# A change to a kernel

A Trainium2 kernel in raw Bass. Each change is traced through the code before it is run; then its result is given, and at the end why.

## The inputs

The reference program's inputs, by name, type and shape:

~~~text
x: float32 [8, 128, 128]
ctx_1024: float32 [8, 128, 128]
mask_Bx1xSxS2_if1: int32 [8, 1, 128, 128]
mask_BxSx1_ff1: float32 [8, 128, 1]
L0_xattn_Wv: float32 [128, 128]
L0_xattn_bv: float32 [128]
L0_xattn_Wk: float32 [128, 128]
L0_xattn_bk: float32 [128]
L0_xattn_Wq: float32 [128, 128]
L0_xattn_bq: float32 [128]
L0_xattn_Wo: float32 [128, 128]
L0_xattn_bo: float32 [128]
L0_xattn_rel_emb: float32 [128, 128]
L0_ffn_clip_x: float32 [1]
L0_ffn_clip_down: float32 [1]
L0_ffn_w_gate: float32 [352, 128]
L0_ffn_w_up: float32 [352, 128]
L0_ffn_w_down: float32 [128, 352]
L1_xattn_wq_w: float32 [128, 128]
L1_xattn_wq_b: float32 [128]
L1_xattn_wk_w: float32 [128, 128]
L1_xattn_wk_b: float32 [128]
L1_xattn_wv_w: float32 [128, 128]
L1_xattn_wv_b: float32 [128]
L1_xattn_wo_w: float32 [128, 128]
L1_xattn_wo_b: float32 [128]
L1_ffn_wqkv: float32 [2, 128, 1536]
L1_ffn_q_scale: float32 [2, 64]
L1_ffn_k_scale: float32 [2, 64]
L1_ffn_wo: float32 [2, 512, 128]
L1_ffn_ln_g: float32 [2, 128]
L1_ffn_ln_b: float32 [2, 128]
L1_ffn_w1: float32 [2, 128, 682]
L1_ffn_b1: float32 [2, 682]
L1_ffn_w2: float32 [2, 341, 128]
L1_ffn_b2: float32 [2, 128]
~~~

## The kernel

This version passes the check below. Parts that the changes do not touch are left out, as marked.

~~~python
from contextlib import ExitStack
import numpy as np
import concourse.bass as bass
from concourse import mybir
F32 = mybir.dt.float32
BF16 = mybir.dt.bfloat16
I32 = mybir.dt.int32
I8 = mybir.dt.int8
ALU = mybir.AluOpType
ACT = mybir.ActivationFunctionType
AX = mybir.AxisListType
P = 128
NB = 8
T = NB * P
H, D = 16, 8
G, HG = 2, 8
LH, LD = 8, 64
FT0 = (128, 128, 96)
I0 = sum(FT0)
FT1 = (128, 128, 85)
HID = sum(FT1)
# ... lines 22 to 27 stand in the diff
QMAX = 127.0
SOFT = 1.0 / float(np.sqrt(np.float32(D)))
C_IDENT, C_SHIFT, C_BAND, C_ROWMASK, C_ROT, C_BANDX, C_END = 0, 128, 256, 384, 392, 648, 648 + 128
A_WQ, A_WK, A_WV, A_WO, A_BV, A_BO, A_BQK, A_REL, A_AM, A_END = 0, 256, 512, 640, 768, 896, 1024, 1028, 1028 + 512, 1548
B_WQ, B_WK, B_WV, B_WO, B_BV, B_BO, B_BQK, B_END = 0, 128, 256, 384, 512, 640, 768, 770
Q_WG, Q_WU, Q_WD, Q_CLIP, Q_END = 0, 384, 768, 1120, 1122
F_QKV, F_WO, F_W1, F_W2, F_B1, F_B2, F_LN, F_SC, F_END = 0, 1536, 2048, 2730, 3114, 3120, 3248, 3250, 3250 + 128
def cross_attention_pack(wq, wk, wv, wo, bq, bk, bv, bo, rel=None, am=None):
    twice = lambda w: np.stack([w.reshape(P, G, 64)] * 2, 2).reshape(P, 256)
    col = lambda b: np.concatenate([b.reshape(G, 64).T] * 2, 0)
    row = lambda b: np.broadcast_to(b, (P, P))
    parts = [twice(wq), twice(wk), wv, wo, row(bv), row(bo), col(bq), col(bk)]
    if rel is not None:
        at = np.clip(np.clip(np.arange(256) - 127, -64, 64) + 64, 0, 127)
        ext = rel[at].T.reshape(G, 64, 256)
        parts += [np.concatenate([ext[g], ext[g]], 0) for g in range(G)] + [am]
    return np.ascontiguousarray(np.concatenate(parts, 1))
def second_attention_pack(wq, wk, wv, wo, bq, bk, bv, bo):
    row = lambda b: np.broadcast_to(b, (P, P))
    return np.ascontiguousarray(np.concatenate([wq, wk, wv, wo, row(bv), row(bo), bq[:, None], bk[:, None]], 1))
def constants():
    c = np.zeros((P, C_END), np.float32)
# ... lines 50 to 67 left out
def build(nc, x_d, ctxT_d, maskT_d, const_d, l0_d, ffn0_d, l1_d, f_d, out_d):
    with ExitStack() as stack:
# ... lines 70 to 72 left out
        def sem(name):
            if name not in sems:
                sems[name] = stack.enter_context(nc.semaphore(name))
            return sems[name]
        X = sb("X", [NB, P])
# ... lines 78 to 86 left out
        ident_b = sb("ident_b", [P], BF16)
# ... lines 88 to 91 left out
        st3 = sb("st3", [3, G, T], BF16)
        stU, stW, stX = (st3[:, k, :, :] for k in range(3))
        rel3 = sb("rel3", [3, G, 256], BF16)
# ... lines 95 to 98 left out
        RSIZE = RING * 2 * NB * QC * HG
        ring = blk16[:, 0:RSIZE].rearrange("p (r b n q h) -> p r b n q h", r=RING, b=2, n=NB, q=QC)
        part1 = blk16[:, RSIZE:RSIZE + 2 * T].rearrange("p (b t) -> p b t", b=2)
        pairs = blk16[:, RSIZE + 2 * T:RSIZE + 2 * T + RING * 2 * NB * QC * 2]\
            .rearrange("p (r b n q o) -> p r (b n) q o", r=RING, b=2, n=NB, q=QC)
        full = sb("full", [2 * G, T])
        rest = sb("rest", [T])
        St = sb("St", [2, 512])
        PT = sb("PT", [HG * NB * P])
        mneg = sb("mneg", [2, 4], BF16)
        O = sb("O", [NB, P])
        OT = sb("OT", [NB, P])
        high_b = O[:, 0:4, :].rearrange("p n q -> p (n q)").bitcast(BF16)
        maskT = OT[:, :, :].rearrange("p n q -> p (n q)").bitcast(I32)
# ... lines 113 to 120 left out
        w_x1 = rest[:, 0:B_END]
# ... lines 122 to 128 left out
        wtmp = full[:, 2, 0:I0 // 4].bitcast(I8)
# ... lines 130 to 133 left out
        gmax = sb("gmax", [2])
        asc = sb("asc", [2])
        ainv = sb("ainv", [2])
        hmax = sb("hmax", [6])
        sdrow = sb("sdrow", [P])
        m1 = sb("m1", [2, HG])
        lneg = sb("lneg", [2, LH])
        tabs = sb("tabs", [2, 2, 2, LD])
        ss = sb("ss", [2 * LH])
        ss_floor = sb("ss_floor", [2 * LH, 2])
        lss = sb("lss", [2 * LH])
        lr0 = sb("lr0", [2 * LH])
        lnt = sb("lnt", [2, 2 * LH])
        lr = sb("lr", [2 * LH])
        lsum = sb("lsum", [2, LH])
        lrec = sb("lrec", [LH])
        def view(base, at, *shape):
            size = int(np.prod(shape))
            names = "abcd"[:len(shape)]
            v = base[:, at:at + size]
            return v if len(shape) == 1 else v.rearrange(f"p ({' '.join(names)}) -> p {' '.join(names)}",
                                                         **dict(zip(names, shape)))
# ... lines 156 to 163 stand in the diff
        xq = view(big, 4608, 512).bitcast(BF16)
        silu = view(big, 5120, 2, 512)
        int8 = view(big, 5120, 768).bitcast(I8).rearrange("p (u c) -> p u c", u=6)
        S1 = view(big, 0, 2, T)
        P1 = view(big, 2048, 2, T)
        HG_ = view(big, 4096, 3, T)
        gelu = view(big, 7168, 4, 256)
        blkf = blk[:, :, :, :, :].rearrange("p a b c d -> p (a b c d)").bitcast(F32)
        OA = full[:, 3, :].rearrange("p (j c) -> p j c", j=2)
        OU = full[:, 3, 0:512].rearrange("p (j c) -> p j c", j=2)
        PA = (view(blkf, 4096, HG, NB, P), view(big, 0, HG, NB, P))
        VPAD = view(blkf, 0, D + 1 + 2 * NB * H * (D + 1))
        kblk = view(blkf, 4096, HG, NB, P)
        R = view(blkf, 0, 2, T)
        SQ = view(blkf, 4096, T)
        T2 = view(blkf, 5120, T)
        QT = view(blkf, 6144, 2, 4, P)
        KT = view(blkf, 7168, 2, 4, P)
        VL = view(blkf, 9216, 3, LH, LD)
        LOT = full[:, 0, 0:512].rearrange("p (a b) -> p a b", a=4)
        hT = full[:, 1, :].rearrange("p (n t) -> p n t", n=NB)
        def one_query_twice(c):
            g, q = c // NCH, (c % NCH) * QC
            src = (part, part1)[g][:, :, :].rearrange("p b (n t o) -> p (b n) t o", n=NB, o=1)
            return src[:, :, q:q + QC, :].to_broadcast([P, 2 * NB, QC, 2])
        block = stack.enter_context(nc.Block())
        @block.sync
        def _(sp):
            sp.dma_start(X[:, :, :], x_d).then_inc(sem("x_in"), 16)
            sp.dma_start(ctxT[:, :], ctxT_d).then_inc(sem("ctx_in"), 16)
            sp.dma_start(w_x[:, :], l0_d).then_inc(sem("l0_in"), 16)
            sp.dma_start(const[:, :], const_d).then_inc(sem("const_in"), 16)
            sp.dma_start(maskT, maskT_d).then_inc(sem("mask_in"), 16)
# ... lines 197 to 204 stand in the diff
            sp.wait_ge(sem("stored"), 48)
        @block.tensor
        def _(pe):
            mm, tr = nc.tensor.matmul, nc.tensor.transpose
            def add(out, l, r, start=False):
                return mm(out, l, r, start=start, stop=False, skip_group_check=True)
            def transpose_norm(k, lo=0, hi=NB):
                for n in range(lo, hi):
                    pe.wait_ge(sem("y"), NB * k + n + 1)
                    i = tr(ps[:, 6 + n // 4, (n % 4) * P:(n % 4 + 1) * P], Y[:, n, :], ident)
                    if n % 4 == 3:
                        i.then_inc(sem("yT_ps"), 1)
            def project(wx, w, src, g, which):
                for c in range(2):
                    i = mm(ps[:, 2 * which + c, :], wx[:, w + P * g:w + P * (g + 1)],
                           src[:, 512 * c:512 * (c + 1)], start=True, stop=True)
                i.then_inc(sem("proj_ps"), 1)
            def second_keys(c):
                i = mm(ps[:, c, :], w_x1[:, B_WK:B_WK + P], ctxT[:, 512 * c:512 * (c + 1)], start=True, stop=True)
                if c == 1:
                    i.then_inc(sem("proj_ps"), 1)
            def values(c, bank, w):
                for n in range(4 * c, 4 * c + 4):
                    i = mm(ps[:, bank, (n % 4) * P:(n % 4 + 1) * P], ctxT[:, P * n:P * (n + 1)],
                           w, start=(n % 4 == 0), stop=True, skip_group_check=True)
                i.then_inc(sem("v_ps"), 1)
            def turn_first_o(h):
                pe.wait_ge(sem("o_norm"), 3 + h)
                for n in range(4 * h, 4 * h + 4):
                    i = tr(ps[:, h, (n % 4) * P:(n % 4 + 1) * P], O[:, n, :], ident)
                i.then_inc(sem("oT_ps"), 1)
            def project_first_o(h):
                pe.wait_ge(sem("oT"), 1 + h)
                for n in range(4 * h, 4 * h + 4):
                    i = mm(ps[:, 2 + h, (n % 4) * P:(n % 4 + 1) * P], OT[:, n, :], w_x[:, A_WO:A_WO + P],
                           start=(n % 4 == 0), stop=True, skip_group_check=True)
                i.then_inc(sem("wo_ps"), 1)
            def turn_second_o(h):
# ... lines 243 to 245 left out
                for n in range(4 * h, 4 * h + 4):
                    i = tr(ps[:, 7, (n % 4) * P:(n % 4 + 1) * P], O[:, n, :], ident)
                i.then_inc(sem("oT_ps"), 1)
            def project_second_o(h):
                pe.wait_ge(sem("oT"), 3 + h)
                for n in range(4 * h, 4 * h + 4):
                    i = mm(ps[:, 7, (n % 4) * P:(n % 4 + 1) * P], OT[:, n, :], w_x1[:, B_WO:B_WO + P],
                           start=(n % 4 == 0), stop=True, skip_group_check=True)
                i.then_inc(sem("wo_ps"), 1)
            pe.wait_ge(sem("ctx_in"), 16)
            pe.wait_ge(sem("l0_in"), 16)
            project(w_x, A_WK, ctxT, 0, 0)
            pe.wait_ge(sem("const_in"), 16)
            transpose_norm(0)
            pe.wait_ge(sem("yT"), 2)
            project(w_x, A_WQ, YT, 0, 1)
            project(w_x, A_WK, ctxT, 1, 2)
            pe.wait_ge(sem("proj"), 2)
            pe.wait_ge(sem("query_rest"), 1)
            project(w_x, A_WQ, YT, 1, 1)
            for c in range(2):
# ... lines 267 to 274 stand in the diff
                elif c == 2:
# ... lines 276 to 283 stand in the diff
                    for st, b in ((stU, 0), (stW, 0), (stX, 1)):
                        add(bank[:, n, :, :], st[:, g, P * n:P * (n + 1)], ring[:, c % RING, b, n, :, :])
                for i in range(QC):
                    off = 127 - (q + i)
# ... lines 288 to 306 stand in the diff
                if n == 0:
                    pe.wait_ge(sem("expd"), NCH * (g + 1))
                if n == 0 and g == 0:
                    pe.wait_ge(sem("v"), 1)
                    pe.wait_ge(sem("value_ones"), 1)
                if n % 4 == 0 and g == 1:
                    pe.wait_ge(sem("o_norm"), n // 4 + 1)
                for h in range(HG):
                    r = 32 * (h // 2)
                    at = (D + 1) * (1 + 2 * (H * n + HG * g + h) - h % 2)
                    i = mm(ps[r:r + 2 * (D + 1), 6 + n // 4, P * (n % 4):P * (n % 4 + 1)], VP0[:, at:at + 2 * (D + 1)],
                           PA[g][:, h, n, :], start=(n % 4 == 0 and h % 2 == 0), stop=True, skip_group_check=True)
                if n % 4 == 3:
                    i.then_inc(sem("o_ps"), 1)
            def turn_outputs_back(g, c):
                pe.wait_ge(sem("oa_taken"), 2 * g + c + 1)
                for k in range(4):
                    i = tr(ps[:, 6 + c, P * k:P * (k + 1)], OA[:, c, P * k:P * (k + 1)], ident)
# ... lines 325 to 341 stand in the diff
                    turn_outputs_back(1, 0)
            turn_first_o(0)
            turn_outputs_back(1, 1)
            project_first_o(0)
            for m in range(2):
                for t, r in enumerate(FT0):
                    pe.wait_ge(sem("wq"), 3 * m + t + 1)
                    i = tr(ps[:, 4, 192 * m + 64 * t:192 * m + 64 * t + r // 2].bitcast(BF16),
                           wq_i[0:r, m, t, :], ident_b[0:r, 0:r])
            i.then_inc(sem("wqT_ps"), 1)
            pe.wait_ge(sem("wq"), 7)
            for t, r in enumerate(FT0):
                tr(ps[0:r, 5, 64 * t:64 * (t + 1)].bitcast(BF16),
                   wd_i[:, P * t:P * t + r], ident_b[:, :])
            mm(ps[:, 5, 192:192 + P], wsc[:, 6:7].to_broadcast([P, P]), ident, start=True, stop=True).then_inc(sem("wqT_ps"), 1)
            turn_first_o(1)
            project_first_o(1)
            pe.wait_ge(sem("l1_in"), 16)
            second_keys(0)
            second_keys(1)
            transpose_norm(1, 0, 4)
            def unread(n, bank):
                for k in range(n):
                    mm(ps[:, bank, :], ident_b[:, :], rel3[:, 0, :, :].rearrange("p g c -> p (g c)"), start=True, stop=True)
# ... lines 366 to 373 left out
            values(0, 4, w_x1[:, B_WV:B_WV + P])
            pe.wait_ge(sem("yT"), 4)
            pe.wait_ge(sem("proj"), 5)
# ... lines 377 to 388 left out
            values(1, 1, w_x1[:, B_WV:B_WV + P])
# ... lines 390 to 402 left out
            def queries1(h):
                for n in range(4 * h, 4 * h + 4):
                    pe.wait_ge(sem("y"), 2 * NB + n + 1)
                    i = tr(ps[:, 6 + h, (n % 4) * P:(n % 4 + 1) * P], Y[:, n, :], ident)
# ... lines 407 to 411 left out
                mm(ps[:, 4 + h, :], w_x1[:, B_WQ:B_WQ + P], YT[:, 512 * h:512 * (h + 1)], start=True, stop=True)\
                    .then_inc(sem("proj_ps"), 1)
            def scores1(n, c):
                if n == 0:
                    pe.wait_ge(sem("proj"), 6)
# ... lines 417 to 420 left out
                if n == 4:
                    pe.wait_ge(sem("proj"), 7)
                for g in range(G):
                    r = 64 * g
                    i = mm(ps[:, 2 * c + g, :].rearrange("p (h k) -> p h k", h=4),
                           full[r:r + 64, 2, P * n:P * (n + 1)], kblk[r:r + 64, 4 * c:4 * c + 4, n, :],
                           start=True, stop=True)
                i.then_inc(sem("scores1"), 1)
            def turn1(u):
                pe.wait_ge(sem("exp1"), u + 1)
                if u == 0:
                    pe.wait_ge(sem("proj"), 7)
                for c in range(2):
                    if u >= 1:
                        pe.wait_ge(sem("pt1"), 2 * (u - 1) + c + 1)
                    for j in range(4):
                        i = tr(ps[:, 4 + c, P * j:P * (j + 1)], S1[:, u % 2, P * (4 * c + j):P * (4 * c + j + 1)], ident)
                    i.then_inc(sem("turned1"), 1)
# ... lines 439 to 446 left out
                        pe.wait_ge(sem("pt1"), 2 * u + h // 4 + 1)
# ... lines 448 to 451 left out
            def turn_back(n):
# ... lines 453 to 457 left out
                for k in range(G):
                    i = tr(ps[:, 7, P * k:P * (k + 1)], OU[:, n % 2, P * k:P * (k + 1)], ident)
                i.then_inc(sem("o_back"), 1)
            def turn_first_z():
                pe.wait_ge(sem("res_added"), 5)
                for n in range(4):
                    pe.wait_ge(sem("z_in"), n + 1)
                    i = tr(ps[:, 7, n * P:(n + 1) * P], Z[:, n, :], ident)
                i.then_inc(sem("zT_ps"), 1)
            def turn_second_z():
                pe.wait_ge(sem("lexp"), 4)
                for n in range(4, NB):
                    pe.wait_ge(sem("z_in"), n + 1)
                    i = tr(ps[:, 4, (n % 4) * P:(n % 4 + 1) * P], Z[:, n, :], ident)
                i.then_inc(sem("zT_ps"), 1)
            def turn_next_z(i, q):
# ... lines 474 to 476 left out
                for n in range(2):
                    t = tr(ps[:, 4, P * n:P * (n + 1)], Z[:, 2 * j + n, :], ident)
                t.then_inc(sem("zT_ps"), 1)
            hidden_done = [0]
            def qkv(i, lo=0, hi=3):
                l, n = divmod(i, NB)
                pe.wait_ge(sem("zT"), n // 4 + 1 if l == 0 else 3 + n // 2)
                if i == 0:
                    pe.wait_ge(sem("less_max"), G * NB - 1 if hi == 2 else G * NB)
# ... lines 486 to 494 left out
            def turn_qk(i):
# ... lines 496 to 498 left out
                elif i >= 2:
# ... lines 500 to 502 left out
                for c in range(2):
                    for j in range(4):
                        t = tr(ps[:, 5 + c, P * j:P * (j + 1)], R[:, i % 2, P * (4 * c + j):P * (4 * c + j + 1)], ident)
                t.then_inc(sem("qkT_ps"), 1)
            def score_band(i):
                if i >= 1:
                    pe.wait_ge(sem("lexp"), 2 * i)
                for c in range(2):
                    for s in range(2):
                        d, r = 64 * s, 64 * ((s + c) % 2)
                        add(ps[d:d + 64, 3 + c, :], ident_b[r:r + 64, r:r + 64],
# ... lines 514 to 517 left out
            def score_heads(i):
                pe.wait_ge(sem("kT"), i + 1)
                for h in range(LH):
                    d, j = 64 * (h % 2), h // 2
                    m = add(ps[:, 3 + h % 2, P * j:P * (j + 1)], QT[d:d + 64, i % 2, j, :], KT[d:d + 64, i % 2, j, :])
# ... lines 523 to 533 left out
            def turn_p(i):
                if i + 1 < 2 * NB:
                    pe.wait_ge(sem("kT"), i + 2)
                for c in range(2):
                    pe.wait_ge(sem("p_norm"), 2 * i + c + 1)
                    for j in range(4):
                        t = tr(ps[:, 5 + c, P * j:P * (j + 1)], S1[:, i % 2, P * (4 * c + j):P * (4 * c + j + 1)], ident)
# ... lines 541 to 558 left out
            def turn_norm(i, q):
                j = q % 4
                pe.wait_ge(sem("lexp"), 2 * i + 1 if i < 2 * NB else 4 * NB)
                for n in range(2):
                    pe.wait_ge(sem("y"), 3 * NB + 2 * q + n + 1)
                    t = tr(ps[:, 3, P * n:P * (n + 1)], Y[:, 2 * j + n, :], ident)
# ... lines 565 to 735 left out
        def _(dve):
            v = nc.vector
            done = [0]
            def step(i):
                i.then_inc(sem("dve_steps"), 1)
                done[0] += 1
# ... lines 742 to 748 left out
            def moments(k, src, lo, hi):
                for n in range(lo, hi):
                    step(v.bn_stats(stats[:, n, :], src[:, n, :]))
                settle()
                for n in range(lo, hi):
                    step(v.bn_aggr(mv[:, n, 0:2], stats[:, n, :]))
                settle()
                v.tensor_reduce(ve[:, lo:hi], mv[:, lo:hi, 1:3], AX.X, ALU.add).then_inc(sem("ln_var"), 1)
            def normalise(k, src, dst, name, lo, hi):
                dve.wait_ge(sem("ln_var"), k + 1)
                dve.wait_ge(sem("ln_root"), k + 1)
                newton(ve[:, lo:hi], r0[:, lo:hi], nt[:, :, lo:hi], rstd[:, lo:hi])
                for n in range(lo, hi):
                    v.tensor_scalar(dst[:, n, :], src[:, n, :], mv[:, n, 0:1], rstd[:, n:n + 1],
                                    ALU.subtract, ALU.mult).then_inc(sem(name), 1)
            def newton(x, r, tmp, out):
                step(v.tensor_tensor(tmp[:, 0, :], r, r, ALU.mult))
                settle()
                step(v.scalar_tensor_tensor(tmp[:, 1, :], tmp[:, 0, :], -0.5, x, ALU.mult, ALU.mult))
                settle()
                step(v.scalar_tensor_tensor(out, tmp[:, 1, :], 1.5, r, ALU.add, ALU.mult))
# ... lines 770 to 794 stand in the diff
                    settle()
                else:
                    dve.wait_ge(sem("pairs"), c - RING + 2)
                src = pairs[:, c % RING].rearrange("p m q (x o) -> p (m q) x o", x=1)
                keep = keep_b[:, :].rearrange("p (m x o) -> p m x o", m=1, o=2)
                v.tensor_tensor(ring[:, c % RING].rearrange("p b n q (x o) -> p (b n q) x o", o=2),
                                src.to_broadcast([P, 2 * NB * QC, HG // 2, 2]),
                                keep.to_broadcast([P, 2 * NB * QC, HG // 2, 2]),
                                ALU.mult).then_inc(sem("ring"), 1)
            def take_values(a, c):
                dve.wait_ge(sem("v_ps"), 2 * a + c + 1)
                rows = (VP0, VPAD)[a][:, D + 1:].rearrange("p (n h d) -> p n h d", n=NB, h=H)
                i = v.tensor_tensor(rows[:, 4 * c:4 * c + 4, :, 0:D],
                                    ps[:, ((6, 7), (4, 1))[a][c], :].rearrange("p (n h d) -> p n h d", n=4, h=H),
                                    (w_x[:, A_BV:A_BV + P], w_x1[:, B_BV:B_BV + P])[a].rearrange("p (o h d) -> p o h d", o=1, h=H)
                                    .to_broadcast([P, 4, H, D]), ALU.add)
                if c == 1:
                    i.then_inc(sem("v"), 1)
                elif a == 1:
                    i.then_inc(sem("v_half"), 1)
                else:
                    step(i)
            def divide(g, c):
                dve.wait_ge(sem("oa_back"), 2 * g + c + 1)
                o = ps[:, 6 + c, :].rearrange("p (x r) -> p x r", r=32)[:, :, 0:2 * (D + 1)]\
                    .rearrange("p x (k d) -> p x k d", k=2)
                r = rec[:, 4 * c:4 * c + 4, :]
                halves = r.rearrange("p n (j k) -> p (n j) k", k=2)
                step(v.reciprocal(halves, o[:, :, :, D]))
                settle()
                step(v.tensor_tensor(r, r, w_x[:, A_AM + 4 * c:A_AM + 4 * c + 4].rearrange("p (n o) -> p n o", o=1)
                                     .to_broadcast([P, 4, HG]), ALU.mult))
                settle()
                for k in range(2):
                    out = O[:, 4 * c:4 * c + 4, 64 * g:64 * (g + 1)].rearrange("p n (j k d) -> p n j k d", k=2, d=D)
                    i = v.tensor_tensor(out[:, :, :, k, :], o[:, :, k, 0:D].rearrange("p (n j) d -> p n j d", n=4),
                                        halves[:, :, k:k + 1].rearrange("p (n j) o -> p n j o", n=4).to_broadcast([P, 4, 4, D]),
                                        ALU.mult)
                    if k == 0:
                        step(i)
                i.then_inc(sem("o_norm"), 1)
            def add_projection(a, c):
                dve.wait_ge(sem("bias_added"), a + 1)
                dve.wait_ge(sem("wo_ps"), 2 * a + c + 1)
                x = X[:, 4 * c:4 * c + 4, :]
                v.tensor_tensor(x, ps[:, (2 + c, 7)[a], :].rearrange("p (n e) -> p n e", n=4), x, ALU.add)\
# ... lines 841 to 846 left out
            def quantise_weight(k):
# ... lines 848 to 854 left out
                step(v.tensor_reduce(sc, src, AX.X, ALU.max, apply_absolute_value=True))
# ... lines 856 to 865 left out
            norm(0, X, Y, "y")
            dve.wait_ge(sem("const_in"), 16)
            step(v.tensor_copy(ident_b[:, :], ident))
# ... lines 869 to 877 left out
            step(v.tensor_tensor(rest[:, 0:512], rel, flat(relU), ALU.subtract))
            settle()
            step(v.tensor_copy(flat(relW), rest[:, 0:512]))
            settle()
            v.tensor_tensor(flat(relX[64:128]), rest[64:128, 0:512], flat(relW[64:128]), ALU.subtract).then_inc(sem("st_set"), 1)
# ... lines 883 to 885 left out
            dve.wait_ge(sem("proj"), 1)
            dve.wait_ge(sem("st_set"), 1)
            two = lambda b: ps[:, b:b + 2, :].rearrange("p b c -> p (b c)")
            step(v.scalar_tensor_tensor(rest[:, :], two(0), w_x[:, A_BQK + 2:A_BQK + 3], stU[:, 0, :], ALU.add, ALU.subtract))
            settle()
            step(v.tensor_copy(stW[:, 0, :], rest[:, :]))
            settle()
            v.tensor_tensor(stX[64:128, 0, :], rest[64:128, :], stW[64:128, 0, :], ALU.subtract).then_inc(sem("st_set"), 1)
            dve.wait_ge(sem("proj"), 2)
            dve.wait_ge(sem("st_set"), 2)
            v.scalar_tensor_tensor(rest[:, :], two(2), w_x[:, A_BQK:A_BQK + 1], high_b, ALU.add, ALU.subtract)\
                .then_inc(sem("query_rest"), 1)
            dve.wait_ge(sem("query_rest"), 1)
            step(v.tensor_copy(part[:, 0, :], rest[:, :]))
            settle()
            step(v.tensor_tensor(part[0:64, 1, :], rest[0:64, :], part[0:64, 0, :], ALU.subtract))
            settle()
            step(v.tensor_copy(part[0:64, 0, :], high_b[0:64, :]))
            settle()
            dve.wait_ge(sem("query_high"), 1)
            for c in range(RING - 1):
                set_ring(c)
# ... lines 908 to 933 stand in the diff
                    settle()
# ... lines 935 to 940 stand in the diff
            moments(1, X, 0, 4)
            normalise(1, X, Y, "y", 0, 4)
            add_projection(0, 1)
            moments(2, X, 4, NB)
            normalise(2, X, Y, "y", 4, NB)
            for c in range(2):
                dve.wait_ge(sem("y"), NB + 4 * c + 4)
                step(v.tensor_reduce(ymax[:, c:c + 1], Y[:, 4 * c:4 * c + 4, :], AX.XY, ALU.max, apply_absolute_value=True))
            settle()
            v.tensor_tensor(pmax[:, 0:1], ymax[:, 0:1], ymax[:, 1:2], ALU.max).then_inc(sem("pmax"), 1)
            def activation_scale(k):
                dve.wait_ge(sem("spread"), k + 1)
                step(v.tensor_reduce(gmax[:, k:k + 1], ps[:, 5, 0:P], AX.X, ALU.max))
                settle()
                step(v.tensor_scalar(asc[:, k:k + 1], gmax[:, k:k + 1], sig[:, k:k + 1], 1.0 / QMAX, ALU.mult, ALU.mult))
                settle()
                step(v.reciprocal(ainv[:, k:k + 1], asc[:, k:k + 1]))
                settle()
            activation_scale(0)
            for c in range(2):
                dve.wait_ge(sem("yT"), 3 + c)
# ... lines 962 to 966 left out
            for u in range(6):
# ... lines 968 to 973 left out
                step(v.tensor_reduce(hmax[0:r, u:u + 1], h, AX.X, ALU.max, apply_absolute_value=True))
            settle()
            v.tensor_reduce(pmax[:, 1:2], hmax[:, :], AX.X, ALU.max).then_inc(sem("pmax"), 1)
# ... lines 977 to 983 left out
            def add_feed_forward(c):
                dve.wait_ge(sem("down_ps"), c + 1)
                t = St[:, c, :].rearrange("p (n e) -> p n e", n=4)
                x = X[:, 4 * c:4 * c + 4, :]
# ... lines 988 to 991 left out
                v.tensor_tensor(x, t, x, ALU.add).then_inc(sem("res_added"), 1)
# ... lines 993 to 995 left out
            moments(3, X, 0, 4)
            take_values(1, 0)
            normalise(3, X, Y, "y", 0, 4)
            add_feed_forward(1)
            moments(4, X, 4, NB)
            take_values(1, 1)
            normalise(4, X, Y, "y", 4, NB)
# ... lines 1003 to 1011 left out
            for u in range(G * NB):
                s = ps[:, 2 * (u % 2):2 * (u % 2) + 2, :].rearrange("p b (h k) -> p (b h) k", k=P)
                dve.wait_ge(sem("scores1"), u + 1)
                step(v.tensor_reduce(m1[:, u % 2, :], s, AX.X, ALU.max))
                if u == 12:
                    add_projection(1, 0)
                    moments(5, X, 0, 4)
                settle()
                if u >= 2:
                    dve.wait_ge(sem("turned1"), 2 * (u - 1))
                v.tensor_tensor(S1[:, u % 2, :].rearrange("p (h k) -> p h k", h=HG), s,
                                m1[:, u % 2, :].rearrange("p (h o) -> p h o", o=1).to_broadcast([P, HG, P]),
                                ALU.subtract).then_inc(sem("less_max"), 1)
                if u in (5, 7, 9):
                    divide_batch((u - 5) // 2)
                elif u == 10:
                    divide_batch(3)
                elif u == 12:
                    normalise(5, X, Z, "z_in", 0, 4)
# ... lines 1031 to 1049 left out
            def sum_squares(i):
                dve.wait_ge(sem("squared"), i + 1)
                step(v.tensor_reduce(ss_floor[:, :, 0], SQ.rearrange("p (h j) -> p h j", j=LD), AX.X, ALU.add))
                settle()
                v.tensor_reduce(ss[:, :], ss_floor[:, :, :], AX.X, ALU.max).then_inc(sem("ss"), 1)
# ... lines 1055 to 1061 left out
            def largest(i):
# ... lines 1063 to 1065 left out
                v.tensor_reduce(lneg[:, i % 2, :], ps[:, 3:5, :].rearrange("p b (h k) -> p (b h) k", k=P),
                                AX.X, ALU.max, negate=True).then_inc(sem("lmax"), 1)
            def add_output(i):
# ... lines 1069 to 1072 left out
                v.tensor_tensor(Z[:, n, :], ps[:, 7, 0:P], Z[:, n, :], ALU.add).then_inc(sem("z"), 1)
# ... lines 1074 to 1081 left out
            def gate_third(q, t):
# ... lines 1083 to 1085 left out
                v.scalar_tensor_tensor(HG_[0:r, t, 256 * j:256 * (j + 1)], ps[0:r, t + 4 * (q == 7), 0:256],
                                       w_f[0:r, l, F_B1 + t:F_B1 + t + 1], gelu[0:r, (3 * q + t) % 4, :],
                                       ALU.add, ALU.mult).then_inc(sem("ghid"), 1)
# ... lines 1089 to 1091 left out
            def add_down(q):
# ... lines 1093 to 1096 left out
                v.tensor_tensor(z, ps[:, 7, 0:256].rearrange("p (n e) -> p n e", n=2), z, ALU.add)\
# ... lines 1098 to 1113 left out
            for i in range(4):
# ... lines 1115 to 1120 left out
                if i == 1:
                    normalise(6, X, Z, "z_in", 4, NB)
# ... lines 1123 to 1126 left out
                if i == 0:
                    add_projection(1, 1)
                    moments(6, X, 4, NB)
# ... lines 1130 to 1173 left out
        def _(act):
            a = nc.scalar.activation
            done = [0]
            def step(i):
                i.then_inc(sem("act_steps"), 1)
                done[0] += 1
# ... lines 1180 to 1185 left out
            def norm_root(k):
                if k == 0:
                    lo, hi = 0, NB
                elif k < 7:
# ... lines 1190 to 1194 left out
            def take_projection(k, w, slot, bank, bias, first=None):
                act.wait_ge(sem("proj_ps"), k + 1)
                src = ps[:, bank:bank + 2, :].rearrange("p b c -> p (b c)")
                if first is not None:
                    step(a(first, src, ACT.Identity, bias=w[:, bias:bias + 1]))
                a(full[:, slot, :], src, ACT.Identity, bias=w[:, bias:bias + 1]).then_inc(sem("proj"), 1)
# ... lines 1201 to 1204 left out
            def take_output(k, c):
                act.wait_ge(sem("oT_ps"), 2 * k + c + 1)
                a(OT[:, 4 * c:4 * c + 4, :], ps[:, (c, 7)[k], :].rearrange("p (n e) -> p n e", n=4), ACT.Copy)\
                    .then_inc(sem("oT"), 1)
            roots = "natural_log_exp_and_others"
            nc.scalar.preload_act_table_set(roots)
            norm_root(0)
            act.wait_ge(sem("l0_in"), 16)
            act.wait_ge(sem("rel_cast"), 1)
            a(relX[0:64], relU[0:64], ACT.Copy).then_inc(sem("lower"), 1)
            act.wait_ge(sem("proj_ps"), 1)
            a(stU[:, 0, :], ps[:, 0:2, :].rearrange("p b c -> p (b c)"), ACT.Identity,
              bias=w_x[:, A_BQK + 2:A_BQK + 3]).then_inc(sem("proj"), 1)
            take_norm(0, 0)
            take_norm(0, 1)
            act.wait_ge(sem("proj_ps"), 2)
            a(high_b, ps[:, 2:4, :].rearrange("p b c -> p (b c)"), ACT.Identity,
              bias=w_x[:, A_BQK:A_BQK + 1]).then_inc(sem("proj"), 1)
            act.wait_ge(sem("proj"), 2)
            a(part[64:128, 1, :], high_b[64:128, :], ACT.Copy).then_inc(sem("query_high"), 1)
            a(stX[0:64, 0, :], stU[0:64, 0, :], ACT.Copy).then_inc(sem("lower"), 1)
            take_projection(2, w_x, 1, 4, A_BQK + 3, stU[:, 1, :])
            take_projection(3, w_x, 3, 2, A_BQK + 1)
            def take_outputs(g, c):
                act.wait_ge(sem("o_ps"), 2 * g + c + 1)
# ... lines 1230 to 1260 stand in the diff
            act.wait_ge(sem("wqT_ps"), 1)
            for m in range(2):
                a(wqT[:, m, :], ps[:, 4, 192 * m:192 * m + I0 // 2].bitcast(BF16), ACT.Copy).then_inc(sem("wqT"), 1)
            take_output(0, 1)
            norm_root(1)
            act.wait_ge(sem("wqT_ps"), 2)
            for t, r in enumerate(FT0):
                a(wdT[0:r, t, :], ps[0:r, 5, 64 * t:64 * (t + 1)].bitcast(BF16), ACT.Copy).then_inc(sem("wqT"), 1)
            a(sdrow[:, :], ps[:, 5, 192:192 + P], ACT.Copy).then_inc(sem("wqT"), 1)
            norm_root(2)
            take_projection(4, w_x1, 0, 0, B_BQK + 1)
            take_norm(1, 0)
            take_norm(1, 1)
            nc.scalar.preload_act_table(ACT.Silu)
            act.wait_ge(sem("x_int8"), 1)
            a(xq[:, 0:512], int8[:, 0, :], ACT.Copy).then_inc(sem("xq"), 1)
            act.wait_ge(sem("gu_scale"), 1)
            for u in range(6):
                t, r = u % 3, FT0[u % 3]
                act.wait_ge(sem("gateup"), u + 1)
                if u >= 2:
# ... lines 1282 to 1284 left out
            for c in range(2):
                for t in range(2):
                    act.wait_ge(sem("h_int8"), 3 * c + t + 1)
                    a(hq[:, t, 512 * c:512 * (c + 1)], int8[:, 3 * c + t, :], ACT.Copy).then_inc(sem("hq"), 1)
            for c in range(2):
# ... lines 1290 to 1293 left out
                a(full[:, 2, 512 * c:512 * (c + 1)], ps[:, 4 + c, :], ACT.Identity, bias=w_x1[:, B_BQK:B_BQK + 1])\
                    .then_inc(sem("proj"), 1)
            def take_turned_z(h):
                act.wait_ge(sem("zT_ps"), h + 1)
                z = ps[:, (7, 4)[h], :].rearrange("p (n t) -> p n t", n=4)
                step(a(hT[0:64, 4 * h:4 * h + 4, :], z[0:64], ACT.Copy))
                a(hT[64:128, 4 * h:4 * h + 4, 1:P], z[64:128, :, 0:P - 1], ACT.Copy).then_inc(sem("zT"), 1)
            def take_next_z(q):
# ... lines 1302 to 1304 left out
                step(a(hT[0:64, 2 * j:2 * j + 2, :], z[0:64], ACT.Copy))
                a(hT[64:128, 2 * j:2 * j + 2, 1:P], z[64:128, :, 0:P - 1], ACT.Copy).then_inc(sem("zT"), 1)
# ... lines 1307 to 1311 left out
            def take_v(i):
# ... lines 1313 to 1315 left out
                a(VL[:, i % 3, :, 0:LD], ps[:, 2, :].rearrange("p (h d) -> p h d", h=LH), ACT.Copy)\
# ... lines 1317 to 1320 left out
            def take_turned_o(i):
# ... lines 1322 to 1324 left out
                a(LOT, ps[:, 5, :].rearrange("p (j t) -> p j t", j=4), ACT.Copy).then_inc(sem("loT"), 1)
            def take_turned_qk(i):
# ... lines 1327 to 1329 left out
                step(a(QT[:, i % 2, :, :], ps[:, 5, :].rearrange("p (j t) -> p j t", j=4), ACT.Copy))
                a(KT[:, i % 2, :, :], ps[:, 6, :].rearrange("p (j k) -> p j k", j=4), ACT.Copy).then_inc(sem("kT"), 1)
# ... lines 1332 to 1343 left out
            def take_turned_p(i):
                for c in range(2):
# ... lines 1346 to 1348 left out
                    a(P1[:, i % 2, 512 * c:512 * (c + 1)], ps[:, 5 + c, :], ACT.Copy).then_inc(sem("p_turned"), 1)
            def take_lower_half(q):
                j = q % 4
                act.wait_ge(sem("z"), 2 * q + 2)
                step(a(O[:, 2 * j:2 * j + 2, 0:64], Z[:, 2 * j:2 * j + 2, 0:64], ACT.Copy))
            def take_shifted_half(q):
# ... lines 1355 to 1357 left out
                a(O[:, 2 * j:2 * j + 2, 64:128], ps[:, 3, 0:P].rearrange("p (n e) -> p n e", n=2), ACT.Copy)\
# ... lines 1359 to 1373 left out
            def take_batch(n):
# ... lines 1375 to 1377 left out
                a(OU[:, n % 2, :], ps[:, 6, 0:2 * P], ACT.Copy).then_inc(sem("o_taken"), 1)
            U = G * NB
            for u in range(U + 1):
                if u >= 1:
                    w = u - 1
                    for c in range(2):
                        act.wait_ge(sem("turned1"), 2 * w + c + 1)
                        if w >= 2:
                            act.wait_ge(sem("weighed1"), w - 1)
                        a(P1[:, w % 2, 512 * c:512 * (c + 1)], ps[:, 4 + c, :], ACT.Copy).then_inc(sem("pt1"), 1)
# ... lines 1388 to 1394 left out
                if u == 15:
                    act.wait_ge(sem("scores1"), G * NB)
# ... lines 1397 to 1482 left out
        def _(pool):
# ... lines 1484 to 1489 left out
            def add_bias(k, bo, y):
                pool.wait_ge(sem("y"), y)
                g_.tensor_tensor(X[:, :, :], X[:, :, :], row(bo), ALU.add).then_inc(sem("bias_added"), 1)
            pool.wait_ge(sem("l0_in"), 16)
            pool.wait_ge(sem("scores"), NCH + 2)
            add_bias(0, w_x[:, A_BO:A_BO + P], NB)
            pool.wait_ge(sem("expd"), G * NCH)
# ... lines 1497 to 1500 left out
            pool.wait_ge(sem("proj"), 5)
            pool.wait_ge(sem("gu_scale"), 1)
            for h in range(HG):
                g_.tensor_scalar(kblk[:, h, :, :], full[:, 0, :].rearrange("p (n t) -> p n t", n=NB),
                                 const[:, C_ROWMASK + h:C_ROWMASK + h + 1], 1.0, ALU.mult, ALU.mult)\
                    .then_inc(sem("key_blocks"), 1)
            pool.wait_ge(sem("l1_in"), 16)
            add_bias(1, w_x1[:, B_BO:B_BO + P], 3 * NB)
# ... lines 1509 to 1521 left out
            def sum_pairs(i):
# ... lines 1523 to 1525 left out
                g_.tensor_tensor(R[:, i % 2, :], R[:, i % 2, :], T2, ALU.add).then_inc(sem("pair_sum"), 1)
            for i in range(4):
                sum_pairs(i)
            for q in range(8):
# ... lines 1530 to 1532 left out
                z, x = Z[:, 2 * j:2 * j + 2, :], X[:, 2 * j:2 * j + 2, :]
                pool.wait_ge(sem("halves"), q + 1)
                i = g_.tensor_tensor(z, z, bias_row(w_f[:, l, F_B2:F_B2 + P]), ALU.add)
                if l == 1:
                    i.then_inc(sem("z_bias1"), 1)
                    pool.wait_ge(sem("z_bias1"), j + 1)
                    i = g_.tensor_tensor(z, z, x, ALU.add)
# ... lines 1540 to 1573 left out
~~~

## The check

Each version is built for the chip and then run in the instruction-level simulator with its race detector on. The run must end, and the outputs must be finite and agree with the reference within bounds. A version can fail by a data race, a semaphore race, a deadlock, NaN or inf, wrong values, a read of memory that it has not written, or a refusal by the build. The simulator fills memory that was never written with NaN and refuses most reads of bytes that still belong to an earlier tile.

## Change 1, to the kernel above

~~~diff
--- before.py
+++ after.py
@@ -22,6 +22,8 @@
 QC = 8
 NCH = P // QC
 RING = 4
+BANKS = 6
+LAG = 4
 EPS = 1e-5
 MASKED = -float(2 ** 66)
 BANDED = -float(2 ** 100)
@@ -156,8 +158,8 @@
         Z = view(zv[:, :], 0, NB, P)
         VP0 = zv[:, :]
         ps = stack.enter_context(nc.psum_tensor("ps", [P, 8, 512], F32))
-        St_b = St[:, :, 0:256].bitcast(BF16)
-        turned_b = ps[:, 4:6, 0:256].bitcast(BF16)
+        St_b = St[:, :, :].rearrange("p a c -> p (a c)").bitcast(BF16).rearrange("p (r c) -> p r c", r=4)
+        turned_b = OT[:, :, :].rearrange("p n q -> p (n q)").bitcast(BF16).rearrange("p (r j k) -> p r j k", r=4, j=4)
         big = PT[:, :]
         HID0 = view(big, 0, 3, T)
         hq = view(big, 3072, 1536).bitcast(BF16).rearrange("p (a b) -> p a b", a=3)
@@ -197,8 +199,14 @@
             sp.dma_start(w_f0[:, :], ffn0_d).then_inc(sem("ffn0_in"), 16)
             sp.dma_start(w_f[:, 0, :], f_d[0]).then_inc(sem("f_in"), 16)
             sp.dma_start(w_f[:, 1, :], f_d[1]).then_inc(sem("f_in"), 16)
-            sp.wait_ge(sem("st_set"), 3)
-            sp.dma_start(w_x1, l1_d).then_inc(sem("l1_in"), 16)
+            for c in range(G * NCH):
+                if c == NCH:
+                    sp.wait_ge(sem("st_set"), 3)
+                    sp.dma_start(w_x1, l1_d).then_inc(sem("l1_in"), 16)
+                sp.wait_ge(sem("st_copied"), c + 1)
+                if c >= 4:
+                    sp.wait_ge(sem("chunk_max"), c - 3)
+                sp.dma_start(turned_b[:, c % 4, :, :], St_b[:, c % 4, :], transpose=True).then_inc(sem(f"turned{c % 4}"), 16)
             for done, lo, hi in ((2, 0, 4), (3, 4, 6), (4, 6, 8)):
                 sp.wait_ge(sem("result"), done)
                 sp.dma_start(out_d[:, lo:hi, :], Z[:, lo:hi, :]).then_inc(sem("stored"), 16)
@@ -267,8 +275,8 @@
                 values(c, 6 + c, w_x[:, A_WV:A_WV + P])
             def score_chunk(c):
                 g, q = c // NCH, (c % NCH) * QC
-                if c >= 4:
-                    pe.wait_ge(sem("expd"), c - 3)
+                if c >= BANKS:
+                    pe.wait_ge(sem("expd"), c - BANKS + 1)
                 if c == 0:
                     pe.wait_ge(sem("st_set"), 2)
                     pe.wait_ge(sem("lower"), 2)
@@ -276,8 +284,9 @@
                     pe.wait_ge(sem("proj"), 4)
                 elif c == NCH:
                     pe.wait_ge(sem("st_set"), 3)
+                    pe.wait_ge(sem("lower"), 3)
                 pe.wait_ge(sem("ring"), c + 1)
-                bank = ps[:, c % 4, :].rearrange("p (n q h) -> p n q h", q=QC, n=NB)
+                bank = ps[:, c % BANKS, :].rearrange("p (n q h) -> p n q h", q=QC, n=NB)
                 add(bank, ident_b[:, :], pen_b[:, :, q:q + QC].rearrange("p n (q o) -> p n q o", o=1)
                     .to_broadcast([P, NB, QC, HG]), start=True)
                 for n in range(NB):
@@ -288,19 +297,10 @@
                     for rl, b in ((relU, 0), (relW, 0), (relX, 1)):
                         last = add(bank[:, :, i, :], rl[:, g, off:off + P], ring[:, c % RING, b, :, i, :])
                 last.then_inc(sem("scores"), 1)
-            def turn_chunk(c):
-                pe.wait_ge(sem("st_copied"), c + 1)
-                if c == 0:
-                    pe.wait_ge(sem("proj"), 3)
-                if c >= 2:
-                    pe.wait_ge(sem("chunk_max"), c - 1)
-                for j in range(4):
-                    i = tr(turned_b[:, c % 2, P * j:P * (j + 1)], St_b[:, c % 2, P * j:P * (j + 1)], ident_b[:, :])
-                i.then_inc(sem("turned"), 1)
             def shift_chunk(c):
                 pe.wait_ge(sem("chunk_max"), c + 1)
                 for j in range(4):
-                    i = add(ps[:, c % 4, P * j:P * (j + 1)],
+                    i = add(ps[:, c % BANKS, P * j:P * (j + 1)],
                             mneg[:, c % 2, j:j + 1].to_broadcast([P, P]), negid_b[:, :])
                 i.then_inc(sem("shifted"), 1)
             def weigh_values(g, n):
@@ -325,17 +325,20 @@
                 i.then_inc(sem("oa_back"), 1)
             pe.wait_ge(sem("consts_b"), 1)
             pe.wait_ge(sem("penalties"), 1)
-            for c in range(G * NCH + 2):
+            for c in range(G * NCH + LAG):
                 if c < G * NCH:
                     score_chunk(c)
-                if 1 <= c <= G * NCH:
-                    turn_chunk(c - 1)
-                if c >= 2:
-                    shift_chunk(c - 2)
-                if 18 <= c < 26:
-                    weigh_values(0, c - 18)
-                if c in (23, 27):
-                    turn_outputs_back(0, (c - 23) // 4)
+                if c == G * NCH + LAG - 1:
+                    turn_outputs_back(0, 1)
+                if c >= LAG:
+                    shift_chunk(c - LAG)
+                if 21 <= c < 25:
+                    weigh_values(0, c - 21)
+                if c == 26:
+                    turn_outputs_back(0, 0)
+                if G * NCH <= c < G * NCH + 2:
+                    weigh_values(0, 2 * (c - G * NCH) + 4)
+                    weigh_values(0, 2 * (c - G * NCH) + 5)
             for n in range(NB):
                 weigh_values(1, n)
                 if n == 5:
@@ -770,25 +773,22 @@
                 settle()
             def split_key_step(k):
                 if k == 0:
+                    dve.wait_ge(sem("query_low"), 1)
                     step(v.tensor_tensor(rest[:, :], full[:, 1, :], stU[:, 1, :], ALU.subtract))
                 elif k == 1:
                     step(v.tensor_copy(stW[:, 1, :], rest[:, :]))
-                elif k == 2:
-                    step(v.tensor_tensor(stX[64:128, 1, :], rest[64:128, :], stW[64:128, 1, :], ALU.subtract))
                 else:
-                    v.tensor_copy(stX[0:64, 1, :], stU[0:64, 1, :]).then_inc(sem("st_set"), 1)
+                    v.tensor_tensor(stX[64:128, 1, :], rest[64:128, :], stW[64:128, 1, :], ALU.subtract)\
+                        .then_inc(sem("st_set"), 1)
             def split_query_step(k):
                 if k == 0:
-                    step(v.tensor_copy(high_b, full[:, 3, :]))
+                    dve.wait_ge(sem("query_cast"), 1)
+                    step(v.tensor_tensor(rest[:, :], full[:, 3, :], high_b, ALU.subtract))
                 elif k == 1:
-                    step(v.tensor_tensor(rest[:, :], full[:, 3, :], high_b, ALU.subtract))
-                elif k == 2:
                     step(v.tensor_copy(part1[:, 0, :], rest[:, :]))
-                elif k == 3:
-                    step(v.tensor_tensor(part1[0:64, 1, :], rest[0:64, :], part1[0:64, 0, :], ALU.subtract))
                 else:
-                    step(v.tensor_copy(part1[0:64, 0, :], high_b[0:64, :]))
-                    v.tensor_copy(part1[64:128, 1, :], high_b[64:128, :]).then_inc(sem("query_split"), 1)
+                    v.tensor_tensor(part1[0:64, 1, :], rest[0:64, :], part1[0:64, 0, :], ALU.subtract)\
+                        .then_inc(sem("query_low"), 1)
             def set_ring(c):
                 if c < RING - 1:
                     step(v.tensor_copy(pairs[:, c], one_query_twice(c)))
@@ -908,26 +908,25 @@
             dve.wait_ge(sem("value_ones"), 1)
             take_values(0, 0)
             take_values(0, 1)
-            for c in range(G * NCH):
-                if c in (NCH + 8, NCH + 12):
-                    divide(0, (c - NCH - 8) // 4)
-                dve.wait_ge(sem("turned"), c + 1)
-                if c >= 2:
-                    dve.wait_ge(sem("shifted"), c - 1)
-                v.tensor_reduce(mneg[:, c % 2, :], turned_b[:, c % 2, :].rearrange("p (j k) -> p j k", j=4),
-                                AX.X, ALU.max).then_inc(sem("chunk_max"), 1)
+            for c in range(G * NCH + LAG - 1):
                 if c + RING - 1 < G * NCH:
                     if c >= 1:
                         dve.wait_ge(sem("scores"), c)
                     set_ring(c + RING - 1)
-                if 3 <= c < 8:
-                    if c == 3:
-                        dve.wait_ge(sem("proj"), 4)
+                if c >= LAG - 1:
+                    k = c - LAG + 1
+                    dve.wait_ge(sem(f"turned{k % 4}"), 16 * (k // 4 + 1))
+                    if k >= 2:
+                        dve.wait_ge(sem("shifted"), k - 1)
+                    v.tensor_reduce(mneg[:, k % 2, :], turned_b[:, k % 4, :, :], AX.X, ALU.max).then_inc(sem("chunk_max"), 1)
+                if c == 27:
+                    divide(0, 0)
+                if c in (2, 3, 4):
                     settle()
-                    split_query_step(c - 3)
-                if 8 <= c < 12:
+                    split_query_step(c - 2)
+                if c in (6, 8, 10):
                     settle()
-                    split_key_step(c - 8)
+                    split_key_step((c - 6) // 2)
                 if c == NCH + 1:
                     dve.wait_ge(sem("clip_exp"), 1)
                     step(v.tensor_scalar(sig[:, :], clipe[:, :], 1.0, None, ALU.add))
@@ -935,6 +934,7 @@
                     step(v.reciprocal(sig[:, :], sig[:, :]))
                 if c in (18, 19, 20, 21, 22, 24, 25):
                     quantise_weight((18, 19, 20, 21, 22, 24, 25).index(c))
+            divide(0, 1)
             divide(1, 0)
             divide(1, 1)
             add_projection(0, 0)
@@ -1230,31 +1230,41 @@
                 a(OA[:, c, :], ps[:, 6 + c, :], ACT.Copy).then_inc(sem("oa_taken"), 1)
             def set_pairs(c):
                 if c == NCH:
-                    act.wait_ge(sem("query_split"), 1)
+                    act.wait_ge(sem("query_split"), 2)
                 if c >= RING:
                     act.wait_ge(sem("ring"), c - RING + 1)
                 a(pairs[:, c % RING], one_query_twice(c), ACT.Copy).then_inc(sem("pairs"), 1)
             act.wait_ge(sem("query_high"), 1)
             act.wait_ge(sem("ring"), 1)
             set_pairs(RING - 1)
-            for i in range(G * NCH + 2):
+            for i in range(G * NCH + LAG):
                 if i == 8:
                     act.wait_ge(sem("ffn0_in"), 16)
                     a(clipe[:, :], w_f0[:, Q_CLIP:Q_CLIP + 2], ACT.Exp, scale=-1.0).then_inc(sem("clip_exp"), 1)
                 if i < G * NCH:
                     act.wait_ge(sem("scores"), i + 1)
-                    if i >= 2:
-                        act.wait_ge(sem("turned"), i - 1)
-                    a(St_b[:, i % 2, :], ps[:, i % 4, :], ACT.Copy).then_inc(sem("st_copied"), 1)
+                    if i >= 4:
+                        act.wait_ge(sem(f"turned{i % 4}"), 16 * (i // 4))
+                    a(St_b[:, i % 4, :], ps[:, i % BANKS, :], ACT.Copy).then_inc(sem("st_copied"), 1)
+                if i == 1:
+                    act.wait_ge(sem("proj"), 4)
+                    a(high_b, full[:, 3, :], ACT.Copy).then_inc(sem("query_cast"), 1)
+                if i == 2:
+                    a(stX[0:64, 1, :], stU[0:64, 1, :], ACT.Copy).then_inc(sem("lower"), 1)
+                if i == 6:
+                    act.wait_ge(sem("query_low"), 1)
+                    a(part1[0:64, 0, :], high_b[0:64, :], ACT.Copy).then_inc(sem("query_split"), 1)
+                if i == 7:
+                    a(part1[64:128, 1, :], high_b[64:128, :], ACT.Copy).then_inc(sem("query_split"), 1)
                 if i + RING < G * NCH:
                     set_pairs(i + RING)
-                if i >= 2:
-                    c, q = i - 2, (i - 2) % NCH * QC
+                if i >= LAG:
+                    c, q = i - LAG, (i - LAG) % NCH * QC
                     act.wait_ge(sem("shifted"), c + 1)
-                    a(PA[c // NCH][:, :, :, q:q + QC], ps[:, c % 4, :].rearrange("p (n q h) -> p h n q", q=QC, n=NB),
+                    a(PA[c // NCH][:, :, :, q:q + QC], ps[:, c % BANKS, :].rearrange("p (n q h) -> p h n q", q=QC, n=NB),
                       ACT.Exp, scale=SOFT).then_inc(sem("expd"), 1)
-                if i in (22, 26):
-                    take_outputs(0, (i - 22) // 4)
+                if i in (25, 33):
+                    take_outputs(0, (i - 25) // 8)
             take_outputs(1, 0)
             take_outputs(1, 1)
             take_output(0, 0)
~~~

### Trace

1. Diff in order.
   - Constants: BANKS = 6, LAG = 4.
   - Views: St_b becomes four 512-column bf16 slots over all of St. turned_b moves from PSUM banks 4 and 5 to OT, four slots of [4, 128] bf16.
   - SP: per chunk it waits on st_copied and chunk_max, then issues a transposing DMA that increments sem(f"turned{c % 4}") by 16. The l1 load moves to c == 16.
   - PE scores: bank c % 6, expd wait c - 5, lower 3 added at c == 16. turn_chunk is removed and shift_chunk uses c % 6.
   - PE loop: 36 trips, with weigh_values and turn_outputs_back moved.
   - DVE: the split steps are shortened (query_cast, query_low), chunk max lags by three trips, and the divides move.
   - ACT: high_b, stX lower and part1 copies are added, query_split waits for 2, exp lags by four, take_outputs runs at i = 25 and 33.

2. Views. St holds 2*512 fp32 = 4096 bytes = 2048 bf16 = 4*512. OT holds 8*128 fp32 = 4096 bytes = 4*4*128 bf16. Both fit. maskT also lies in OT. The first transpose follows st_copied 1, hence scores 1, which PE issues only after its penalties wait. The code that makes the penalties is left out. The later writer of OT, take_output(0, 0), comes after ACT's wait for shifted 32, which follows chunk_max 32, so the last reduction is done.

3. Is the DMA operand legal? It is two-byte, issued from SP, lands in SBUF, and has 128 partitions. The Trainium skill (DMA: Bandwidth & Descriptors) asks for HWDGE, a 2-byte dtype, an SBUF destination, a partition count that is a multiple of 16 and 32-byte alignment; slots of 1024 bytes keep the spacing. All the printed transposes come from one stream. Whether the builder accepts [128, 512] into [128, 4, 128] cannot be settled from the printed lines, so a small doubt stays.

4. Slot reuse. Chunk 4 goes to St_b slot 0; ACT i = 4 waits turned0 >= 16, so transpose 0 is complete. SP at c = 4 waits chunk_max 1, so reduction 0 has read turned_b slot 0. At c = 31, slot 3: ACT waits turned3 >= 16*7, SP waits chunk_max 28. DVE k = 31 waits turned3 >= 128. Transposes c and c + 4 on one semaphore cannot be in flight together, because the second follows st_copied, which follows the full count of the first. Within the loop this is sound.

5. PSUM banks. Chunk 4 enters bank 4, which held the group 1 key projection. PE waited proj 4 at c == 2, after take_projection(2) gave proj 3. Chunk 6 reuses bank 0 after expd 1. The last chunks 28 and 29 use banks 4 and 5; weigh_values(1, 0) waits expd 32 before the weight transposes go there. No overlap.

6. Could the loop lock up? PE trip c needs expd c - 5; ACT gives that at i = c - 2, needing shifted c - 5 from PE trip c - 2. shift_chunk(c - 4) needs chunk_max c - 3, from DVE trip c - 1, which needs scores c - 1. SP stops at 16 for st_set 3, given at DVE trip 10, whose reduction needs only chunk 7. These all advance.

7. Outputs. weigh_values(0, 0..3) at 21..24 gives o_ps 1; ACT i = 25 takes it; PE 26 turns it; DVE 27 divides. n = 4..7 run at 32 and 33, ACT i = 33 takes them, and PE 35 turns them before shift_chunk(31). divide(0, 1) follows the DVE loop and gives o_norm 2 before weigh_values(1, 4). Order holds.

8. Split steps. ACT writes high_b after proj 4 and gives query_cast; DVE trips 2, 3, 4 follow with settles and give query_low; ACT i = 6 and 7 then fill part1 and give query_split 2, awaited by set_pairs(16) at i = 12. Key step 0 rewrites rest only after query_low. The stX lower half gives lower 3, awaited by PE at 16. Each closes.

9. New semaphore names. f"turned{c % 4}" yields turned0, turned1, turned2 and turned3. Is any already in use? turn1 of the second attention has `i.then_inc(sem("turned1"), 1)`, ACT has `act.wait_ge(sem("turned1"), 2 * w + c + 1)`, and DVE has `dve.wait_ge(sem("turned1"), 2 * (u - 1))`. The helper reads `if name not in sems`, so an equal name returns the same semaphore. Chunks 1, 5, ..., 29 are eight transposes of 16, leaving turned1 at 128 before the second attention. No printed line clears it.

10. Effect on ACT. At u = 1, w = 0, c = 0, the wait is turned1 >= 1; at the end, w = 15, c = 1, it is >= 32. Both lie below 128, so the old DMA increments satisfy every one of them. ACT then does `a(P1[:, w % 2, ...], ps[:, 4 + c, :], ACT.Copy)`, while PE's turn1(0) writes `ps[:, 4 + c, ...]` only after exp1 and proj 7. The only printed link from those PE writes to this read was turned1. With w = 0 the weighed1 wait is absent. PE's write and ACT's read of bank 4 are therefore unordered; the Trainium skill (PSUM) says such an overlap in one bank and quadrant is a collision.

11. Effect on DVE. At u = 2 the wait is turned1 >= 2, also met at once. DVE overwrites S1 slot 0 while turn1(0) may still be reading it. scores1 3 does not visibly prove that turn1(0) finished; the order of those PE calls is left out. Step 10 stands without it.

12. Is it rather a semaphore race? Inside the score loop turned1 receives only its serialised DMAs, and PE's increments begin much later. The later waits are met by fixed old increments, not by competing ones; the consequence is a lost edge between memory accesses. A detector could still name the shared semaphore first, and the stale bank 4 data would give wrong values if nothing were detected.

13. Weighing. The chunk pipeline closes in its slots, banks and progress. The name collision is met on every schedule once the second attention starts, since 128 exceeds every threshold there. The forecast is a data race on PSUM bank 4 between PE's transpose and ACT's copy, with a semaphore race the next likeliest label and a refusal of the DMA shape a small remainder.

Verdict before the run: it fails with a data race (chance of passing: 4 in 100).

### Result

The version failed with a data race.

~~~text
PsumBankConflict: PSUM bank conflict (core 0): PE WRITE(ps) and the earlier Activation READ(ps) both use PSUM bank 4, partitions 0-31, and nothing orders them: the earlier instruction is Activation instruction #150 and engine PE is only synchronized with Activation instructions through #149.
Prior Instruction I-5817 : ACT Activation wait:S[turned1]>=1 out=[dt.float32@PT_set+2048:[[8192, 128], [1, 512]]] in=[dt.float32@ps_set+2048:[[4096, 128], [1, 512]], 0, 1, 0] func=ActivationFunctionType.Copy  update:S[pt1]++1
Current Instruction I-2358 :  PE Matmult wait:S[proj]>=7 out=[dt.float32@ps_set+2048:[[4096, 128], [1, 128]]] in=[dt.float32@const_set:[[776, 128], [1, 128]], dt.float32@PT_set:[[8192, 128], [1, 128]]] start_tensor_calc=True stop_tensor_calc=True is_transpose=True tile_size=(128, 128) tile_position=(0, 0) 
~~~

## Trying a fix

Steps 9 and 10 found it: Activation's copy (#150) passes its turned1>=1 wait on old DMA counts and reads bank 4 unordered with PE's transpose, which knows Activation only through #149. The chunk DMAs need names of their own at all three uses; step 11's DVE wait heals too.

~~~diff
--- before.py
+++ after.py
@@ -207,5 +207,5 @@
                 if c >= 4:
                     sp.wait_ge(sem("chunk_max"), c - 3)
-                sp.dma_start(turned_b[:, c % 4, :, :], St_b[:, c % 4, :], transpose=True).then_inc(sem(f"turned{c % 4}"), 16)
+                sp.dma_start(turned_b[:, c % 4, :, :], St_b[:, c % 4, :], transpose=True).then_inc(sem(f"chunk_turned{c % 4}"), 16)
             for done, lo, hi in ((2, 0, 4), (3, 4, 6), (4, 6, 8)):
                 sp.wait_ge(sem("result"), done)
@@ -916,5 +916,5 @@
                 if c >= LAG - 1:
                     k = c - LAG + 1
-                    dve.wait_ge(sem(f"turned{k % 4}"), 16 * (k // 4 + 1))
+                    dve.wait_ge(sem(f"chunk_turned{k % 4}"), 16 * (k // 4 + 1))
                     if k >= 2:
                         dve.wait_ge(sem("shifted"), k - 1)
@@ -1245,5 +1245,5 @@
                     act.wait_ge(sem("scores"), i + 1)
                     if i >= 4:
-                        act.wait_ge(sem(f"turned{i % 4}"), 16 * (i // 4))
+                        act.wait_ge(sem(f"chunk_turned{i % 4}"), 16 * (i // 4))
                     a(St_b[:, i % 4, :], ps[:, i % BANKS, :], ACT.Copy).then_inc(sem("st_copied"), 1)
                 if i == 1:
~~~

turned1 again counts only PE's increments in the second attention, so ACT's copy and DVE's overwrite of S1 wait for the transposes as before the change. The four chunk semaphores keep their thresholds. One more semaphore is allocated, and a left-out line might use a chosen name; both are unlikely to matter. A fault later in the kernel, hidden until now, is the larger remainder, though the change leaves the later stages alone. Chance of passing: 90 in 100.

The patched version passed the check.

The pass confirms the reused name as the fault and shows no second one behind it under this check; the patched version was not run on a chip. The patch cures the fault: the three uses of the chunk count move together and no wait is added. It gives up nothing of the change, at the cost of one more semaphore name. That the DVE wait of step 11 was also at fault was not tested alone.

## Why change 1 failed

A wait for at least a count is met by any increments on that semaphore, whoever made them, and the helper's `if name not in sems` makes equal names one semaphore. Before the change the chunk transposes counted on `turned`, so the second attention's semaphore started from zero. On a chip the satisfied wait lets ACT copy whatever the bank held before; by the Trainium skill's PSUM page, an overlap there raises `PSUM_COLLISION` with wrong data (not run).

The trace in hindsight. The forecast was right, by the true cause: steps 9 and 10 decided it. The doubt of step 3 is settled by the failing run itself, which got past the build with the same DMA shapes that the patched version keeps. Step 2 leaned on left-out lines for the penalties, and step 11 on the left-out order of PE calls; the patched version gives that DVE wait its own count again too. The semaphore race weighed in step 12 was not what the checker reported: PE's increments, which the early waits did not count, come after the DMA increments that they did count, and that order is safe for a wait for at least a count.

To carry over. When a change adds semaphore names, expand those built from a format string and search the whole kernel for each name; if one is already used, compare the value left behind with every later threshold on it.
